# A change to a kernel

A Trainium2 kernel in Tile for eight cores. Each change is traced through the code before it is run; then its result is given, and at the end why.

## The inputs

From the reference program:

~~~python
kernel_name = 'mk_adj_resnorm_d1_adj_r2_368dfd'
_drawn_inputs = setup_float32
def setup_float32(seed: int=0):
    np.random.seed(seed)
    _w = jnp.asarray
    def _rec_inputs():
        import jax
        import jax.numpy as jnp
        _gk = jax.random.key(0)
        x = -0.0005963 + 1.001 * jax.random.normal(jax.random.fold_in(_gk, 1), (2048, 256), jnp.float32)
        _a = jax.random.bernoulli(jax.random.fold_in(_gk, 2), 0.0078125, (2048, 2048))
        _a = jnp.logical_or(_a, jnp.swapaxes(_a, -1, -2))
        _a = jnp.logical_or(_a, jnp.eye(2048, dtype=bool))
        _af = _a.astype(jnp.float32)
        adj = _af
        return (x, adj)
    x, adj = _rec_inputs()
    def _L0_gnn_setup():
        import jax, jax.numpy as jnp
        import numpy as np
        N = 3072
        D_IN = 256
        D_OUT = 256
        DENSITY = 0.005
        key = jax.random.key(0)
        ks = jax.random.split(key, 12)
        x = jax.random.normal(ks[0], (N, D_IN), dtype=jnp.float32)
        adj_a = (jax.random.uniform(ks[1], (N, N)) < DENSITY).astype(jnp.float32)
        adj_b = (jax.random.uniform(ks[2], (N, N)) < DENSITY).astype(jnp.float32)
        W_sa = jax.random.normal(ks[3], (D_IN, D_OUT), dtype=jnp.float32) * (1.414 / np.sqrt(D_IN + D_OUT))
        a_sa = jax.random.normal(ks[4], (1, 2 * D_OUT), dtype=jnp.float32) * (1.414 / np.sqrt(1 + 2 * D_OUT))
        stdv = 1.0 / np.sqrt(D_OUT)
        W_gcnb = jax.random.uniform(ks[5], (D_IN, D_OUT), minval=-stdv, maxval=stdv, dtype=jnp.float32)
        b_gcnb = jax.random.uniform(ks[6], (D_OUT,), minval=-stdv, maxval=stdv, dtype=jnp.float32)
        s = 1.0 / np.sqrt(2 * D_IN)
        Wa = jax.random.uniform(ks[7], (1, 2 * D_IN), minval=-s, maxval=s, dtype=jnp.float32)
        ba = jax.random.uniform(ks[8], (1,), minval=-s, maxval=s, dtype=jnp.float32)
        Wb = jax.random.uniform(ks[9], (1, 2 * D_IN), minval=-s, maxval=s, dtype=jnp.float32)
        bb = jax.random.uniform(ks[10], (1,), minval=-s, maxval=s, dtype=jnp.float32)
        return {'x': x, 'adj_a': adj_a, 'adj_b': adj_b, 'W_sa': W_sa, 'a_sa': a_sa, 'W_gcnb': W_gcnb, 'b_gcnb': b_gcnb, 'Wa': Wa, 'ba': ba, 'Wb': Wb, 'bb': bb}
    _L0_gnn_all = _L0_gnn_setup()
    _L0_gnn_in = {k: v for k, v in _L0_gnn_all.items() if k in ('W_sa', 'a_sa', 'W_gcnb', 'b_gcnb', 'Wa', 'ba', 'Wb', 'bb')}
    del _L0_gnn_all
    return {'x': x, 'adj': adj, 'L0_gnn_W_sa': _L0_gnn_in['W_sa'], 'L0_gnn_a_sa': _L0_gnn_in['a_sa'], 'L0_gnn_W_gcnb': _L0_gnn_in['W_gcnb'], 'L0_gnn_b_gcnb': _L0_gnn_in['b_gcnb'], 'L0_gnn_Wa': _L0_gnn_in['Wa'], 'L0_gnn_ba': _L0_gnn_in['ba'], 'L0_gnn_Wb': _L0_gnn_in['Wb'], 'L0_gnn_bb': _L0_gnn_in['bb']}
def setup_float32(seed=0):
    import zlib
    import numpy as np
    out = dict(_drawn_inputs(seed))
    spreads = {}
    factors = {'L0_gnn_a_sa': 5.401, 'L0_gnn_b_gcnb': 8.0, 'L0_gnn_Wa': 4.394}
    for name, (base, spread) in spreads.items():
        noise = np.random.default_rng([zlib.crc32(name.encode()), seed]).standard_normal(out[name].shape)
        drawn = base * np.exp(spread * noise) if base else spread * noise
        out[name] = jnp.asarray(drawn.astype(out[name].dtype))
    for name, factor in factors.items():
        out[name] = (out[name] * factor).astype(out[name].dtype)
    return out
def setup_inputs():
    return {k: jnp.asarray(v).astype(jnp.bfloat16) for k, v in setup_float32(0).items()}
~~~

## The kernel

This version passes the check below.

~~~python
import math
import concourse.bass as bass
import concourse.tile as tile
from concourse import mybir
from concourse.libnrt import ArmIdentity
from concourse.masks import make_identity
from concourse.replica_groups import get_dma_mask_from_physical, logical_to_physical_core_id
BF = mybir.dt.bfloat16
F32 = mybir.dt.float32
ACT = mybir.ActivationFunctionType
ALU = mybir.AluOpType
AX = mybir.AxisListType
P = 128
N = 2048
D = 256
R = 256
NT = N // P
NODE = 128
NWARM = 10
def input_shard_spec():
    return {"adj": (("core_a", "core_b", "hbm"), None)}
def kernel(tc, ins, outs):
    nc = tc.nc
    x, adj = ins["x"], ins["adj"]
    W_sa, a_sa = ins["L0_gnn_W_sa"], ins["L0_gnn_a_sa"]
    W_g, b_g = ins["L0_gnn_W_gcnb"], ins["L0_gnn_b_gcnb"]
    Wa, ba, Wb, bb = (ins["L0_gnn_" + k] for k in ("Wa", "ba", "Wb", "bb"))
    out = outs[0]
    PE, V, S, G = nc.tensor, nc.vector, nc.scalar, nc.gpsimd
    def mm(o, l, r, start=False, stop=False):
        PE.matmul(o, lhsT=l, rhs=r, start=start, stop=stop, skip_group_check=True)
    with (
        tc.sbuf_pool(name="sb", bufs=1) as sb,
        tc.psum_pool(name="ps", bufs=1) as ps,
        tc.manual_schedule(),
    ):
        wsa = sb.tile([P, 2, D], BF, name="wsa")
        acol = sb.tile([P, 4], BF, name="acol")
        arow = sb.tile([1, 2 * D], BF, name="arow")
        xown = sb.tile([P, 2, D], BF, name="xown")
        x_sb = sb.tile([P, NT, D], BF, name="x_sb")
        adj_sb = sb.tile([P, 2, N], BF, name="adj_sb")
        wgx = sb.tile([P, 2, D + 2], BF, name="wgx")
        brow = sb.tile([P, D + 2], BF, name="brow")
        wc = sb.tile([P, 2, 4], BF, name="wc")
        wcol = sb.tile([P, 2, 4], BF, name="wcol")
        slp = sb.tile([P, 2, 2], BF, name="slp")
        ident = sb.tile([P, P], BF, name="ident")
        ones = sb.tile([P, R], BF, name="ones")
        mhalf = sb.tile([P, 2], F32, name="mhalf")
        lneps = sb.tile([P, 1], F32, name="lneps")
        every = [sb.tile([P, 7, D], BF, name=f"every{t}") for t in range(2)]
        mine = [sb.tile([P, D], BF, name=f"mine{t}") for t in range(2)]
        st = sb.tile([P, 2, 9], F32, name="st")
        junk = sb.tile([P, 1], F32, name="junk")
        junk2 = sb.tile([P, 1], F32, name="junk2")
        sro = sb.tile([P, 2], F32, name="sro")
        srg = sb.tile([P, 8, 2], F32, name="srg")
        dhg = [sb.tile([P, 8, D + 2], BF, name=f"dhg{t}") for t in range(2)]
        def load_x(eng, lo, hi):
            eng.dma_start(out=x_sb[:, lo:hi, :], in_=x[P * lo : P * hi, :].rearrange("(t p) d -> p t d", p=P))
        def load_adj(eng, q):
            eng.dma_start(
                out=adj_sb[:, :, 512 * q : 512 * q + 512],
                in_=adj[:, 512 * q : 512 * q + 512].rearrange("(t p) j -> p t j", t=2),
            )
        nc.sync.dma_start(out=wsa[:], in_=W_sa.rearrange("(c p) d -> p c d", p=P))
        load_adj(nc.sync, 0)
        nc.sync.dma_start(out=arow[:], in_=a_sa[:, :])
        pid = S.partition_id()
        S.dma_start(out=xown[:], in_=x[bass.ds(pid * R, R), :].rearrange("(t p) d -> p t d", t=2))
        load_x(nc.sync, 0, 4)
        load_adj(nc.sync, 1)
        load_adj(nc.sync, 2)
        load_x(nc.sync, 4, 6)
        load_x(nc.sync, 6, 8)
        load_x(nc.sync, 8, 10)
        V.memset(ones[:], 1.0)
        V.memset(brow[:], 0.0)
        make_identity(nc, ident[:])
        G.memset(mhalf[:], -0.5)
        G.memset(lneps[:], math.log(1e-5))
        S.activation(junk[:], lneps[:], ACT.Exp)
        for t in range(2):
            V.memset(every[t][:], 0.0)
        V.memset(st[:, :, 6:8], 0.0)
        V.memset(st[:, :, 8:9], 4e-5 * D)
        pm = ps.tile([P, 512], F32, name="pm")
        psl = ps.tile([P, 512], F32, name="psl")
        pT = ps.tile([P, 2, R], F32, name="pT")
        pz = [ps.tile([P, 512], F32, name=f"pz{t}") for t in range(2)]
        def tr_tile(dt, name):
            return ps.tile([P, 1024 if dt == BF else 512], dt, name=name, tag="tr", bufs=3)
        adjT = sb.tile([P, NT, R], BF, name="adjT")
        e1 = sb.tile([P, NT, R], BF, name="e1")
        dm = sb.tile([P, NT, R], BF, name="dm")
        e2 = sb.tile([P, NT, R], BF, name="e2")
        down = sb.tile([P, 2], F32, name="down")
        dho = [sb.tile([P, D + 2], BF, name=f"dho{t}") for t in range(2)]
        xTo = sb.tile([P, 2, R], BF, name="xTo")
        eps = sb.tile([P, 2], F32, name="eps")
        wsaT = sb.tile([P, 2, D], BF, name="wsaT")
        Tb = sb.tile([P, 2, R], BF, name="Tb")
        gate = sb.tile([P, 2, 2], F32, name="gate")
        v1 = sb.tile([P, 2, D], F32, name="v1")
        iga = sb.tile([P, 2], F32, name="iga")
        rs = sb.tile([P, 2], F32, name="rs")
        x2 = sb.tile([P, 2, D], BF, name="x2")
        mv = sb.tile([P, 2, 2], F32, name="mv")
        rstd = sb.tile([P, 2], F32, name="rstd")
        z = [sb.tile([P, D], F32, name=f"z{t}") for t in range(2)]
        th = [sb.tile([P, D], BF, name=f"th{t}") for t in range(2)]
        y = [sb.tile([P, D], BF, name=f"y{t}") for t in range(2)]
        pas = {}
        def warm(n):
            for _ in range(n):
                mm(pz[1][:, 0:R], ones[:, 0:P], ones[:], start=True, stop=True)
        def nsr(j):
            return srg[:, j // 2, j % 2 : j % 2 + 1]
        def adj_transposes(q, lo=0, hi=4, into=None):
            dst = tr_tile(BF, f"pa{q}")[:] if into is None else into
            for u in range(lo, hi):
                pas[4 * q + u] = dst
                j = 4 * q + u
                for t in range(2):
                    PE.transpose(
                        dst[:, u * R + t * P : u * R + t * P + P], adj_sb[:, t, j * P : j * P + P], ident[:]
                    )
        def adj_evac(q, copy, lo=0, hi=4):
            copy(adjT[:, 4 * q + lo : 4 * q + hi, :].rearrange("p t i -> p (t i)"), pas[4 * q + lo][:, R * lo : R * hi])
        def t_mms(q, lo=0, hi=4):
            for j in range(4 * q + lo, 4 * q + hi):
                for c in range(2):
                    mm(pT[:, c, :], x_sb[:, j, c * P : c * P + P], adjT[:, j, :],
                       start=j == 0 and c == 0, stop=j == NT - 1)
        def p_mms(t, par, k, qs=range(4)):
            lo, hi, dst = parts[t][k]
            n = hi - lo + (hi == D)
            for j in (4 * q + 2 * u + par for q in qs for u in range(2)):
                mm(dst[:, 0:n], e2[:, j, t * P : t * P + P], dhg[par][:, j // 2, lo : lo + n],
                   start=j == 0, stop=j == NT - 1)
        def exps(par, qs):
            for j in (4 * q + 2 * u + par for q in qs for u in range(2)):
                S.activation(e1[:, j, :], psl[:, 0:R], ACT.Exp, bias=nsr(j))
        def masks(q):
            js = slice(4 * q, 4 * q + 4)
            V.tensor_scalar(dm[:, js, :], adjT[:, js, :], 0.0, None, op0=ALU.not_equal)
        def mins(par, q, lo=0, hi=R):
            w = (slice(None), slice(4 * q + par, 4 * q + 4, 2), slice(lo, hi))
            V.tensor_tensor(e2[w], e1[w], dm[w], op=ALU.min)
        def own_rows(t):
            if t == 0:
                S.activation(dho[t][:, 0:D], pz[t][:, 0:D], ACT.Copy, scale=down[:, t : t + 1])
            else:
                V.tensor_scalar(dho[t][:, 0:D], pz[t][:, 0:D], down[:, t : t + 1], None, op0=ALU.mult)
            G.tensor_copy(dho[t][:, D : D + 2], down[:, t : t + 1].to_broadcast([P, 2]))
        def spread(t):
            return cc.remote_dma_broadcast_einops(
                dhg[t][:], dho[t][:], remote_sem=cc.sems[1 + t], repeat="R p f -> S p R f"
            )
        with tc.collective(replica_groups=[list(range(8))], shared_outs=[srg[:], dhg[0][:], dhg[1][:]], sems=3) as cc:
            warm(NWARM)
            ptw = tr_tile(BF, "ptw")
            for dc in range(2):
                for kc in range(2):
                    PE.transpose(
                        ptw[:, dc * D + kc * P : dc * D + kc * P + P], wsa[:, kc, dc * P : dc * P + P], ident[:]
                    )
            V.tensor_copy(wsaT[:].rearrange("p a b -> p (a b)"), ptw[:, 0:512])
            adj_transposes(0, 0, 2)
            pac = pm[:, 8:12]
            for c in range(4):
                mm(pac[:, c : c + 1], arow[:, P * c : P * c + P], ones[0:1, 0:1], start=c == 0, stop=True)
            V.tensor_copy(acol[:], pac)
            adj_evac(0, S.copy, 0, 2)
            pxo = [tr_tile(BF, "pxo"), pz[0][:].bitcast(BF)]
            for kc in range(2):
                for t in range(2):
                    PE.transpose(pxo[kc][:, t * P : t * P + P], xown[:, t, kc * P : kc * P + P], ident[:])
            pw = pm[:, 16:20].rearrange("p (k s) -> p k s", k=2)
            for kc in range(2):
                for dc in range(2):
                    mm(pw[:, kc, :], wsaT[:, dc, kc * P : kc * P + P],
                       acol[:].rearrange("p (s c) -> p c s", s=2)[:, dc, :],
                       start=kc == 0 and dc == 0, stop=dc == 1)
            V.tensor_copy(xTo[:, 0, :], pxo[0][:, 0:R])
            V.tensor_scalar(wcol[:, :, 0:2], pw, -0.99, None, op0=ALU.mult)
            V.tensor_copy(xTo[:, 1, :], pxo[1][:, 0:R])
            V.scalar_tensor_tensor(
                wcol[:, :, 2:4], in0=pw, scalar=-0.99, in1=wcol[:, :, 0:2], op0=ALU.mult, op1=ALU.subtract
            )
            V.tensor_scalar(x2[:], xown[:], 2.0, None, op0=ALU.mult)
            V.memset(x_sb[:, 10, 0:1], 0.0)
            adj_transposes(0, 2, 4, into=tr_tile(BF, "pa0b")[:])
            adj_evac(0, S.copy, 2, 4)
            t_mms(0, 0, 1)
            psc = pm[:, 32:36].rearrange("p (t s) -> p t s", t=2)
            for t in range(2):
                for k, (kc, v) in enumerate(((0, 0), (1, 0), (0, 2), (1, 2))):
                    mm(psc[:, t, :], xTo[:, kc, t * P : t * P + P], wcol[:, kc, v : v + 2],
                       start=t == 0 and k == 0, stop=k == 3)
            V.tensor_copy(sro[:], psc[:, :, 1])
            t_mms(0, 1, 2)
            inc = cc.remote_dma_broadcast_einops(srg[:], sro[:], remote_sem=cc.sems[0], repeat="R p f -> S p R f")
            load_x(nc.sync, 10, 12)
            load_adj(nc.sync, 3)
            load_x(nc.sync, 12, 16)
            with nc.allow_non_contiguous_dma(reason="small columns"):
                for g, w in enumerate((Wa, Wb)):
                    nc.sync.dma_start(out=wc[:, g, :], in_=w.rearrange("o (c p) -> p (o c)", p=P))
            for c in range(2):
                nc.sync.dma_start(out=wgx[:, c, 0:D], in_=W_g[c * P : c * P + P, :])
            nc.sync.dma_start(out=brow[0:1, 0:D], in_=b_g.rearrange("(o d) -> o d", o=1))
            for o, src in enumerate((ba, bb)):
                nc.sync.dma_start(out=brow[0:1, D + o : D + o + 1], in_=src.rearrange("(o d) -> o d", o=1))
            V.tensor_copy(slp[:, :, 0], psc[:, :, 0])
            V.tensor_tensor(slp[:, :, 1], psc[:, :, 0], slp[:, :, 0], op=ALU.subtract)
            S.activation(down[:], psc[:, :, 1], ACT.Exp, scale=0.01 / 0.99)
            S.activation(eps[:], psc[:, :, 0], ACT.Exp, bias=lneps[:], scale=-0.01 / 0.99)
            for t in range(2):
                for kc in range(2):
                    mm(pz[t][:, 0:D], xTo[:, kc, t * P : t * P + P], wsa[:, kc, :], start=kc == 0, stop=kc == 1)
            own_rows(0)
            masks(0)
            own_rows(1)
            inc0 = spread(0)
            pa1 = tr_tile(BF, "pa1")[:]
            adj_transposes(1, 0, 2, into=pa1)
            for t in range(2):
                for v in range(2):
                    mm(psl[:, t * P : t * P + P], slp[:, t, v : v + 1].to_broadcast([P, P]), ident[:],
                       start=t == 0 and v == 0, stop=v == 1)
            adj_transposes(1, 2, 4, into=pa1)
            adj_evac(1, V.tensor_copy, 0, 2)
            adj_evac(1, V.tensor_copy, 2, 4)
            cc.wait_inc(cc.sems[0], inc, acquire=[srg[:]])
            exps(0, range(4))
            adj_transposes(2)
            adj_evac(2, V.tensor_copy)
            G.tensor_copy(junk[:], e1[:, 12, 0:1])
            incs = [inc0, spread(1)]
            G.tensor_copy(wgx[:, :, D : D + 2], wc[:, :, 0:2].rearrange("p g c -> p c g"))
            for t in range(2):
                cc.wait_inc(cc.sems[1 + t], incs[t], acquire=[dhg[t][:]])
        with tc.collective(replica_groups=[list(range(8))], shared_outs=[every[0][:], every[1][:]], sems=3) as cc:
            t_mms(0, 2, 4)
            t_mms(1)
            adj_transposes(3)
            t_mms(2)
            masks(1)
            mins(0, 0)
            mins(0, 1)
            adj_evac(3, V.tensor_copy)
            t_mms(3)
            masks(2)
            masks(3)
            mins(0, 2)
            mins(0, 3)
            exps(1, range(4))
            V.tensor_copy(Tb[:].rearrange("p a b -> p (a b)"), pT[:].rearrange("p a b -> p (a b)"))
            for q in range(2):
                mins(1, q)
            for q in range(2, 4):
                mins(1, q, 0, P)
            parts = [
                [(128, 256, pz[0]), (0, 128, pm)],
                [(192, 256, pz[1]), (64, 192, tr_tile(F32, "pl")), (0, 64, psl)],
            ]
            sums = [dst[:, hi - lo : hi - lo + 1] for lo, hi, dst in (parts[0][0], parts[1][0])]
            pv = [tr_tile(F32, f"pv{t}") for t in range(2)]
            def value_bias(t):
                mm(pv[t][:, 0 : D + 2], ones[:, 0:P], brow[:], start=True)
                for c in range(2):
                    mm(pv[t][:, D : D + 2], xTo[:, c, t * P : t * P + P], wc[:, :, 2 + c])
            def gate_mms(t):
                for c in range(2):
                    mm(pv[t][:, D : D + 2], Tb[:, c, t * P : t * P + P], wgx[:, c, D : D + 2], stop=c == 1)
            def value_mms(t):
                n = D if t else D + 2
                for c in range(2):
                    mm(pv[t][:, 0:n], Tb[:, c, t * P : t * P + P], wgx[:, c, 0:n], stop=c == 1)
            def gates():
                for t in range(2):
                    S.activation(gate[:, t, :], pv[t][:, D : D + 2], ACT.Tanh, scale=0.5)
                G.tensor_scalar(gate[:], gate[:], 1.0, 1e-20, op0=ALU.add, op1=ALU.max)
            def value_scale(t):
                S.activation(v1[:, t, :], pv[t][:, 0:D], ACT.Copy, scale=gate[:, t, 1:2])
            for q in range(4):
                if q == 3:
                    for t in range(2):
                        value_bias(t)
                    gate_mms(1)
                    value_mms(0)
                    gates()
                    value_scale(0)
                for k in range(2):
                    p_mms(0, 0, k, (q,))
            for k in range(2):
                p_mms(0, 1, k)
            value_mms(1)
            def seen(t):
                V.tensor_copy(junk2[:], v1[:, t, 0:1])
            def gate_inv():
                V.reciprocal(iga[:], gate[:, :, 0])
            def row_scale(t):
                V.scalar_tensor_tensor(
                    rs[:, t : t + 1], in0=sums[t], scalar=eps[:, t : t + 1], in1=iga[:, t : t + 1],
                    op0=ALU.add, op1=ALU.mult,
                )
            def row_inv(t):
                V.reciprocal(rs[:, t : t + 1], rs[:, t : t + 1])
            def gated(t, k):
                lo, hi, src = parts[t][k]
                V.scalar_tensor_tensor(
                    z[t][:, lo:hi], in0=src[:, 0 : hi - lo], scalar=rs[:, t : t + 1], in1=v1[:, t, lo:hi],
                    op0=ALU.mult, op1=ALU.add,
                )
                S.activation(th[t][:, lo:hi], z[t][:, lo:hi], ACT.Tanh, scale=0.25)
            def norm_y(t):
                V.tensor_tensor(y[t][:], th[t][:], x2[:, t, :], op=ALU.add)
            def norm_aggr(t):
                V.bn_aggr(mv[:, t, :], st[:, t, :])
                if t == 0:
                    G.tensor_tensor(rstd[:, 0:1], mv[:, 0, 1:2], mhalf[:, 0:1], op=ALU.pow)
                else:
                    S.activation(rstd[:, 1:2], mv[:, 1, 1:2], ACT.Abs_reciprocal_sqrt)
            def norm_out(t):
                V.tensor_scalar(
                    mine[t][:], y[t][:], mv[:, t, 0:1], rstd[:, t : t + 1], op0=ALU.subtract, op1=ALU.mult
                )
            def send(t):
                for arm in tc.SwitchCoreId([mybir.EngineType.Pool], n=NODE):
                    rank = arm.logical % 8
                    base = arm.logical - rank
                    if rank == 0:
                        if t == 0:
                            cc.wait_entry_barrier(synchronizes=[every[0][:], every[1][:]])
                        incs = 0
                        for r in range(1, 8):
                            m = get_dma_mask_from_physical(logical_to_physical_core_id(base + r), arm.pa.phys)
                            incs += m.bit_count()
                        cc.wait_inc(cc.sems[t], incs, acquire=[every[t][:]])
                    else:
                        dst = ArmIdentity(logical_to_physical_core_id(base), n=NODE)
                        m = get_dma_mask_from_physical(arm.pa.phys, dst.pa.phys)
                        cc.remote_dma(
                            every[t][:, rank - 1, :], mine[t][:], remote_sem=cc.sems[t], local_sem=cc.sems[2],
                            pid=dst.pa.pnc, routing_id=dst.pa.rid, dma_engine_mask=m,
                        )
            def sends_done():
                for arm in tc.SwitchCoreId([mybir.EngineType.Pool], n=NODE):
                    rank = arm.logical % 8
                    if rank:
                        dst = logical_to_physical_core_id(arm.logical - rank)
                        m = get_dma_mask_from_physical(arm.pa.phys, dst)
                        cc.wait_inc(cc.sems[2], 2 * m.bit_count(), acquire_for_writing=[mine[0][:], mine[1][:]])
            for src in (sro, dho[0], dho[1]):
                G.memset(src[:, 0:1], 0.0)
            mins(1, 2, P, R)
            mins(1, 3, P, R)
            gate_inv()
            for k in range(3):
                for par in range(2):
                    p_mms(1, par, k)
            row_scale(0)
            row_inv(0)
            seen(0)
            gated(0, 0)
            gated(0, 1)
            value_scale(1)
            row_scale(1)
            norm_y(0)
            row_inv(1)
            V.bn_stats(st[:, 0, 0:6], y[0][:])
            gated(1, 0)
            norm_aggr(0)
            gated(1, 1)
            gated(1, 2)
            norm_out(0)
            send(0)
            norm_y(1)
            V.bn_stats(st[:, 1, 0:6], y[1][:])
            norm_aggr(1)
            norm_out(1)
            send(1)
            sent = G.memset(junk[:], 0.0)
            sends_done()
        oview = out.rearrange("(r t p) d -> t p r d", t=2, p=P)
        for t in range(2):
            nc.sync.dma_start(out=oview[t, :, 0, :], in_=mine[t][:])
        stores = [nc.sync.dma_start(out=oview[t, :, 1:8, :], in_=every[t][:]) for t in range(2)]
        tc.add_manual_dep(stores[0].ins, sent.ins.name,
            mybir.DependencyInfo(mybir.DependencyClass.Sync, mybir.DependencyReason.DATA), reason="sends first")
~~~

## The check

Each version is built for the chip and then run in the instruction-level simulator with its race detector on. The run must end, and the outputs must be finite and agree with the reference within bounds. A version can fail by a data race, a semaphore race, a deadlock, NaN or inf, wrong values, a read of memory that it has not written, or a refusal by the build. The simulator fills memory that was never written with NaN and refuses most reads of bytes that still belong to an earlier tile. Tile gives a tile its slot at its first write; tiles of one tag take their slots in the order in which the code first writes them, while other ready work may be reordered; a deadlock over slots is found when the kernel is built.

## Change 1, to the kernel above

~~~diff
--- before.py
+++ after.py
@@ -41,7 +41,9 @@
         x_sb = sb.tile([P, NT, D], BF, name="x_sb")
         adj_sb = sb.tile([P, 2, N], BF, name="adj_sb")
         wgx = sb.tile([P, 2, D + 2], BF, name="wgx")
-        brow = sb.tile([P, D + 2], BF, name="brow")
+        brow = sb.tile([P, 2], BF, name="brow")
+        bbc = sb.tile([P, D], BF, name="bbc")
+        wrow = sb.tile([8, P], BF, name="wrow")
         wc = sb.tile([P, 2, 4], BF, name="wc")
         wcol = sb.tile([P, 2, 4], BF, name="wcol")
         slp = sb.tile([P, 2, 2], BF, name="slp")
@@ -75,6 +77,8 @@
         load_x(nc.sync, 4, 6)
         load_x(nc.sync, 6, 8)
         load_x(nc.sync, 8, 10)
+        for g, w in enumerate((Wa, Wb)):
+            nc.sync.dma_start(out=wrow[4 * g : 4 * g + 4, :], in_=w.rearrange("o (c p) -> (o c) p", p=P))
         V.memset(ones[:], 1.0)
         V.memset(brow[:], 0.0)
         make_identity(nc, ident[:])
@@ -204,15 +208,12 @@
             inc = cc.remote_dma_broadcast_einops(srg[:], sro[:], remote_sem=cc.sems[0], repeat="R p f -> S p R f")
             load_x(nc.sync, 10, 12)
             load_adj(nc.sync, 3)
+            nc.sync.dma_start(out=bbc[:], in_=b_g.rearrange("(o d) -> o d", o=1).to_broadcast([P, D]))
             load_x(nc.sync, 12, 16)
-            with nc.allow_non_contiguous_dma(reason="small columns"):
-                for g, w in enumerate((Wa, Wb)):
-                    nc.sync.dma_start(out=wc[:, g, :], in_=w.rearrange("o (c p) -> p (o c)", p=P))
             for c in range(2):
                 nc.sync.dma_start(out=wgx[:, c, 0:D], in_=W_g[c * P : c * P + P, :])
-            nc.sync.dma_start(out=brow[0:1, 0:D], in_=b_g.rearrange("(o d) -> o d", o=1))
             for o, src in enumerate((ba, bb)):
-                nc.sync.dma_start(out=brow[0:1, D + o : D + o + 1], in_=src.rearrange("(o d) -> o d", o=1))
+                nc.sync.dma_start(out=brow[0:1, o : o + 1], in_=src.rearrange("(o d) -> o d", o=1))
             V.tensor_copy(slp[:, :, 0], psc[:, :, 0])
             V.tensor_tensor(slp[:, :, 1], psc[:, :, 0], slp[:, :, 0], op=ALU.subtract)
             S.activation(down[:], psc[:, :, 1], ACT.Exp, scale=0.01 / 0.99)
@@ -239,18 +240,24 @@
             adj_evac(2, V.tensor_copy)
             G.tensor_copy(junk[:], e1[:, 12, 0:1])
             incs = [inc0, spread(1)]
-            G.tensor_copy(wgx[:, :, D : D + 2], wc[:, :, 0:2].rearrange("p g c -> p c g"))
             for t in range(2):
                 cc.wait_inc(cc.sems[1 + t], incs[t], acquire=[dhg[t][:]])
         with tc.collective(replica_groups=[list(range(8))], shared_outs=[every[0][:], every[1][:]], sems=3) as cc:
             t_mms(0, 2, 4)
             t_mms(1)
+            pwc = pm[:].bitcast(BF)[:, 0:8]
+            PE.transpose(pwc, wrow[:], ident[0:8, 0:8])
             adj_transposes(3)
             t_mms(2)
             masks(1)
             mins(0, 0)
             mins(0, 1)
-            adj_evac(3, V.tensor_copy)
+            V.tensor_copy(wc[:].rearrange("p g c -> p (g c)"), pwc)
+            G.tensor_copy(wgx[:, :, D : D + 2], wc[:, :, 0:2].rearrange("p g c -> p c g"))
+            pv = [tr_tile(F32, "pv0"), tr_tile(F32, "pv1")]
+            V.tensor_copy(pv[1][:, 0:D], bbc[:])
+            for lo in (0, 2):
+                adj_evac(3, V.tensor_copy, lo, lo + 2)
             t_mms(3)
             masks(2)
             masks(3)
@@ -267,37 +274,39 @@
                 [(192, 256, pz[1]), (64, 192, tr_tile(F32, "pl")), (0, 64, psl)],
             ]
             sums = [dst[:, hi - lo : hi - lo + 1] for lo, hi, dst in (parts[0][0], parts[1][0])]
-            pv = [tr_tile(F32, f"pv{t}") for t in range(2)]
-            def value_bias(t):
-                mm(pv[t][:, 0 : D + 2], ones[:, 0:P], brow[:], start=True)
-                for c in range(2):
-                    mm(pv[t][:, D : D + 2], xTo[:, c, t * P : t * P + P], wc[:, :, 2 + c])
+            def value_bias():
+                mm(pv[0][:, 0:D], ident[:], bbc[:], start=True)
+                for t in range(2):
+                    cols = pv[0][:, D + 2 * t : D + 2 * t + 2]
+                    mm(cols, ones[:, 0:P], brow[:])
+                    for c in range(2):
+                        mm(cols, xTo[:, c, t * P : t * P + P], wc[:, :, 2 + c])
             def gate_mms(t):
                 for c in range(2):
-                    mm(pv[t][:, D : D + 2], Tb[:, c, t * P : t * P + P], wgx[:, c, D : D + 2], stop=c == 1)
+                    mm(pv[0][:, D + 2 * t : D + 2 * t + 2], Tb[:, c, t * P : t * P + P], wgx[:, c, D : D + 2])
             def value_mms(t):
                 n = D if t else D + 2
                 for c in range(2):
                     mm(pv[t][:, 0:n], Tb[:, c, t * P : t * P + P], wgx[:, c, 0:n], stop=c == 1)
             def gates():
-                for t in range(2):
-                    S.activation(gate[:, t, :], pv[t][:, D : D + 2], ACT.Tanh, scale=0.5)
+                S.activation(
+                    gate[:].rearrange("p t g -> p (t g)"), pv[0][:, D : D + 4], ACT.Tanh, scale=0.5
+                )
                 G.tensor_scalar(gate[:], gate[:], 1.0, 1e-20, op0=ALU.add, op1=ALU.max)
             def value_scale(t):
                 S.activation(v1[:, t, :], pv[t][:, 0:D], ACT.Copy, scale=gate[:, t, 1:2])
             for q in range(4):
-                if q == 3:
-                    for t in range(2):
-                        value_bias(t)
-                    gate_mms(1)
-                    value_mms(0)
-                    gates()
-                    value_scale(0)
                 for k in range(2):
                     p_mms(0, 0, k, (q,))
+            value_bias()
+            gate_mms(1)
+            value_mms(0)
+            gates()
+            value_mms(1)
+            for t in range(2):
+                value_scale(t)
             for k in range(2):
                 p_mms(0, 1, k)
-            value_mms(1)
             def seen(t):
                 V.tensor_copy(junk2[:], v1[:, t, 0:1])
             def gate_inv():
@@ -367,7 +376,6 @@
             seen(0)
             gated(0, 0)
             gated(0, 1)
-            value_scale(1)
             row_scale(1)
             norm_y(0)
             row_inv(1)
~~~

### Trace

1. Hunks in order.
 - Hunk 1: `brow` shrinks to [128,2]. New SBUF tiles are `bbc` [128,256] BF and `wrow` [8,128] BF.
 - Hunk 2: two sync DMAs fill `wrow` rows 0..3 and 4..7 from `Wa` and `Wb`.
 - Hunk 3: `bbc` is loaded from `b_g` by a broadcast source. The column loads of `wc` and the `b_g` row of `brow` go away. `ba` and `bb` land in `brow[0:1, 0:2]`.
 - Hunk 4: the G copy into `wgx[:, :, D:D+2]` moves to the second collective. A PE transpose `wrow` -> `pwc` (bank of `pm`) and a V copy to `wc` are added. `pv[0]` and `pv[1]` (tag "tr") are made earlier, `V.tensor_copy(pv[1][:, 0:D], bbc[:])` seeds PSUM, and `adj_evac(3)` is split into two.
 - Hunk 5: `value_bias` works on `pv[0]` only, and both tiles' gates sit in `pv[0][:, 256:260]`. The value block moves behind the loop over `q`, and `value_mms(1)` and `value_scale(1)` move up.
 - Hunk 6: the late `value_scale(1)` is removed.

2. `wrow` and `wc`. Does the transpose keep the old layout? The old load was `"o (c p) -> p (o c)"`, so `wc[p,g,c] = w_g[128c+p]`. The new load puts w_g[128c+p] at `wrow[4g+c, p]`. The transpose gives `pwc[p, 4g+c]`, and `"p g c -> p (g c)"` writes it to `wc[p,g,c]`. For g=0, c=0 this is column 0; for g=1, c=3 it is column 7. The identity slice `ident[0:8, 0:8]` starts on partition 0 as `wrow` does. All 8 rows are written before the read, and the layout is the same.

3. `pwc` in PSUM. It is 8 bf16 columns, bytes 0..15 of the `pm` bank, with unit step and an even count, so every pair is an aligned word. Is anything live in `pm`? `pac`, `pw` and `psc` were read in the first collective. The transpose clears the bank's bits, but the next group there, `p_mms(0, 0, 1)`, begins with `start=j == 0`. That matmul covers columns 0..127, which overlap `pwc`, and Tile orders it behind the V read of `pwc`. No conflict remains.

4. `wgx[:, :, D:D+2]`. The G copy reads `wc` in SBUF and stands after the V copy that writes it. The first readers, `gate_mms(1)` and `value_mms(0)`, come later in the code. `value_bias` reads `wc[:, :, 2 + c]`, columns also written by the V copy. Names and writers match.

5. `bbc` and `brow`. The DMA source has step 0, and a source may repeat; the destination names each element once. `brow` is zeroed by `V.memset(brow[:], 0.0)` and then gets two elements of row 0, so `ones.T @ brow` gives (ba, bb) in every partition. Nothing unwritten is read.

6. Slots of tag "tr", bufs=3. First writes run ptw, pa0, pxo, pa0b, pa1, pa2, pa3, then pv1 (the V copy), pv0 (`value_bias`), pl (`p_mms(1, ., 1)`). If the slots pass on in that order, pa3 follows pa0b, pv1 follows pa1, pv0 follows pa2, and pl follows pa3. pa1 and pa2 were evacuated in the first collective, and pa3 is evacuated directly after the seed. Is pv1 writing before pv0 a cycle? The V copy waits for pa1's evacuation, which is earlier on V itself, and for the `bbc` DMA. There is none. Banks: pm, psl, pT, two pz and three tr make 8.

7. Split `adj_evac(3)`. For lo=0, `pas[12]` columns 0..511 go to `adjT[:, 12:14]`; for lo=2, `pas[14]` columns 512..1023 go to `adjT[:, 14:16]`. Both entries are the same pa3 tile. `t_mms(3)` finds all four.

8. `pv[0]` accumulation. `mm(pv[0][:, 0:D], ident[:], bbc[:], start=True)` clears the bank's bits, writes the bias into columns 0..255 and sets their bits. Columns 256..259 then have clear bits: the `brow` matmul for t=0 overwrites 256..257, and for t=1 overwrites 258..259. The xTo products add. `gate_mms(1)` adds to 258..259, and `value_mms(0)` with n=258 adds to 0..257. One tanh over `D : D + 4` fills `gate` in order (t, g). Tile 0's values and both tiles' gates come out right.

9. `pv[1]` accumulation. Which matmul starts this bank? `value_mms(1)` has n=256, with c=0 and c=1 calling `mm` with the default `start=False`. No other matmul writes `pv[1]`; the former `mm(pv[t][:, 0 : D + 2], ones[:, 0:P], brow[:], start=True)` is gone for t=1. The bias now comes solely from the V copy. The Trainium skill's PSUM page says that VectorE writes neither set nor clear `has_written`, and that a matmul without `first_mm` adds only where the bit is set. What are the bits then?

10. History of that bank. All earlier tr tiles are BF and written only by `PE.transpose`: ptw, pa0, pxo, pa0b, pa1, pa2, pa3. `warm` uses pz[1], the column matmuls use pm, and T uses pT. The same page says that a 2-byte transpose clears the bank's bits as `first_mm` does, and that one with bf16 output was not seen to set them on its own outputs. So after pa1's transposes the bits of all four quadrants of that bank are clear. A different rotation gives the same answer, since every tr bank has only bf16 transposes behind it.

11. Consequence. At c=0, `value_mms(1)` meets clear bits: it overwrites the bias seed with Tb·W_g and sets the bits. At c=1 it adds. `pv[1]` therefore holds T·W without `b_g`, finite and written. `value_scale(1)` passes that into `v1[:, 1, :]`, so half of every core's rows (t=1) lose the bias.

12. Is the loss large enough? `b_g` is uniform in ±1/16 times 8, so ±0.5 with rms about 0.29. It enters z multiplied by a gate between 0 and 2, then tanh(0.25 z), and is added to 2x before normalisation. That shifts outputs of order 1 by some hundredths over 1024 rows. The bounds are not printed. The input set scales this bias up by 8, which makes its absence visible, yet some doubt stays here.

13. Remaining moves. The value block now follows `p_mms(0, 0, k, (3,))`. It reads `Tb`, written by V after `t_mms(3)`. `gates()` runs before both `value_scale` calls, and `value_mms(1)` precedes `value_scale(1)`. `seen(0)` and `gated(1, k)` still have written `v1`. No semaphore wait was removed. The V write of fp32 PSUM from SBUF bf16 is legal.

14. Forecast. Layouts, slots and ordering hold, and no hang or race shows. The one fault is certain on every schedule by the stated bit rules: the seed of `pv[1]` is overwritten by a matmul that was meant to add to it. The run should finish with finite, wrong values in the t=1 rows. Two things could save it: loose bounds, or transposes that leave the bits set.

Verdict before the run: it gives wrong values (chance of passing: 23 in 100).

### Result

The version passed the check.

## Why change 1 passed

A near version read memory that it had not written, or went out of bounds:

~~~text
concourse.bass_interp.WorkerFailure: Worker process crashed during simulation: 1 (exit code 1), 2 (exit code 1), 3 (exit code 1), 4 (exit code 1), 5 (exit code 1), 6 (exit code 1), 8 (exit code 1)
Worker 1 raised RuntimeError: Attempt to read data for sbuf tensor wc_112 (id: 16) accessed memory that's uninitialized
(The other workers' errors are in this exception's `raised`, and on stderr.)
~~~

From that version to this one:

~~~diff
--- before.py
+++ after.py
@@ -241,5 +241,4 @@
             G.tensor_copy(junk[:], e1[:, 12, 0:1])
             incs = [inc0, spread(1)]
-            G.tensor_copy(wgx[:, :, D : D + 2], wc[:, :, 0:2].rearrange("p g c -> p c g"))
             for t in range(2):
                 cc.wait_inc(cc.sems[1 + t], incs[t], acquire=[dhg[t][:]])
@@ -255,4 +254,5 @@
             mins(0, 1)
             V.tensor_copy(wc[:].rearrange("p g c -> p (g c)"), pwc)
+            G.tensor_copy(wgx[:, :, D : D + 2], wc[:, :, 0:2].rearrange("p g c -> p c g"))
             pv = [tr_tile(F32, "pv0"), tr_tile(F32, "pv1")]
             V.tensor_copy(pv[1][:, 0:D], bbc[:])
~~~

The place most easily broken is the narrow `wgx[:, :, D : D + 2]` copy. `wc` is no longer loaded by DMA; its only writer is `V.tensor_copy(wc[:].rearrange("p g c -> p (g c)"), pwc)` in the second collective. The near version kept the `G.tensor_copy` that reads `wc[:, :, 0:2]` in the first collective, before that writer, and its message names a read of uninitialised `wc`. Dependencies follow the order in which the code accesses a tile, so a reader written first has no write to wait for. Here the G copy stands right after the V copy and so waits for it. `gate_mms(1)` and `value_mms(0)` come later still. In the kernel before change 1, the DMAs into `wc` preceded the G copy.

The seed `V.tensor_copy(pv[1][:, 0:D], bbc[:])` under matmuls without start was the other risk. The run shows only that the output stayed within bounds. Either the simulator found the bits set and added to the seed, or it lost the bias and the bounds allowed it; the run does not tell which. The Trainium skill's PSUM page predicts clear bits after bf16 transposes, and calls 0 the only safe seed. On a chip: not run, and this pass does not answer it.

The trace in hindsight. Steps 10 to 12 led to the wrong forecast, and the run does not show which of them failed. Step 10 concluded "the bits of all four quadrants of that bank are clear" from what the PSUM page measured on silicon, and step 11 carried that into certain loss of the bias in the simulator. That the simulator clears and withholds bits on a bf16 transpose as the chip does was assumed without support.

Step 12 estimated a shift of "some hundredths" against bounds that are not printed, so even a lost bias did not establish a failure. Step 14 called the fault certain on every schedule, and only afterwards named both ways out. What the code does show is that `pv[1]` gets no matmul with `start=True` and that its bank held only transposes before. That makes the seed a real risk under the page's rule, not a settled failure of the check.

Step 4 did visit the lines of the near version's fault and closed them correctly; the layout count in step 2 holds too, but does not bear on that fault. The passing version still has the unstarted accumulation on `pv[1]`.

To carry over. When a DMA load is replaced by an on-chip transpose and copy, check that every reader of the tile now stands after the new writer in the code. For a VectorE seed under unstarted matmuls, keep the chip's bit rule apart from what the check can reveal.
